# A change to a kernel

A Trainium2 kernel in raw Bass. Each change is traced through the code before it is run; then its result is given, and at the end why.

## The inputs

From the reference program:

~~~python
kernel_name = 'mk_gnn_preln_d4_gnn_r8_87cd6f'
~~~

The reference program's inputs, by name, type and shape:

~~~text
x: float32 [12500, 32]
src: int32 [200000]
dst: int32 [200000]
edge_attr_32: float32 [200000, 32]
edge_type_86: int32 [200000]
edge_weight: float32 [200000]
L0_gnn_W: float32 [32, 32]
L0_gnn_b: float32 [32]
L0_gnn_eps: float32 [1]
L1_gnn_weight: float32 [16, 32, 32]
L1_gnn_w_comp: float32 [86, 16]
L1_gnn_self_loop_weight: float32 [32, 32]
L1_gnn_A1_w: float32 [32, 32]
L1_gnn_A1_b: float32 [32]
L1_gnn_A2_w: float32 [32, 32]
L1_gnn_A2_b: float32 [32]
L1_gnn_rel_emb: float32 [86, 32]
L2_gnn_W: float32 [32, 32]
L2_gnn_b: float32 [32]
L3_gnn_W: float32 [32, 32]
L3_gnn_b: float32 [32]
~~~

## The kernel

This version passes the check below. Parts that the changes do not touch are left out, as marked.

~~~python
import concourse.bass as bass
from concourse import mybir
from contextlib import ExitStack
F32 = mybir.dt.float32
I32 = mybir.dt.int32
BF16 = mybir.dt.bfloat16
ALU = mybir.AluOpType
ACT = mybir.ActivationFunctionType
AX = mybir.AxisListType
P = 128
N_NODES, N_EDGES, D = 12500, 200000, 32
RELS, BASES = 86, 16
EPS = 1e-5
BLOCKS = -(-N_NODES // P)
LAST_NODES = N_NODES - (BLOCKS - 1) * P
TILES = -(-N_EDGES // P)
ROWCH = -(-TILES // P)
# ... lines 18 to 21 left out
EXN = BLOCKS - 1
EXW = -(-BLOCKS // WB) - 1
EXTRAS = EXN + EXW
LOTS, HB = 4, 4
BODY = LOTS * HB
STEPS_N = -(-(EXN + TILES) // BODY) * BODY
STEPS_W = -(-(TILES + EXW) // BODY) * BODY
# ... lines 29 to 31 left out
LAST_LOTS = -(-((TILES + EXW - 1) % BODY + 1) // HB)
C = tuple(n // BODY for n in (STEPS_W, STEPS_N, STEPS_W, STEPS_W))
BEFORE = tuple(sum(C[:l]) for l in range(5))
MAIN = (N_EDGES // P) // BODY
TAIL = STEPS_W - MAIN * BODY
P1_LOTS = -(-BLOCKS // 4)
FAR = float(1 << 20)
FEAT = BLOCKS * D
BANK = 512
GROUPS = -(-BLOCKS // 4)
BANKS = -(-FEAT // BANK)
# ... lines 43 to 49 stand in the diff
PASSES = ((0, (0, 0, 0, 1)), (1, (1, 1, 2, 2)))
AHEAD = 2
YC = BASES + D
def gnn(nc, x_in, src, dst, edge_attr, etype, weight, W0, b0, eps0, W1, wcomp, wself, A1, A1b, A2, A2b,
# ... lines 54 to 57 left out
    rowsD = nc.dram_tensor("edge_rows", (ROWCH * P, 4 * P), F32, kind="Internal").ap()
    stepsD = nc.dram_tensor("step_rows", (STEPS_N, 2 * P), BF16, kind="Internal").ap()
    windowN = nc.dram_tensor("step_window_narrow", (STEPS_N, 1), I32, kind="Internal").ap()
    windowW = nc.dram_tensor("step_window_wide", (STEPS_W, 1), I32, kind="Internal").ap()
    attrD = nc.dram_tensor("attr_tail", (TAIL * P, D), F32, kind="Internal").ap()
    ctx = ExitStack()
    with ctx:
        ctx.enter_context(nc.allow_non_contiguous_dma("small weights and window offsets"))
        def sb(name, shape, dt=F32):
            return ctx.enter_context(nc.sbuf_tensor(name, shape, dt))
        def sem(name):
            return ctx.enter_context(nc.semaphore(name))
# ... lines 70 to 78 left out
        tT = sb("tT", [P, GROUPS * P])
        tabs = sb("tabs", [P, 4, COLS])
        DLOC, BLK, WGT, SRC = range(4)
        srcT = tabs[:, SRC, :].bitcast(I32)
        node = sb("node", [P, COLS], BF16)
        lastT = sb("last", [P, 2, COLS], BF16)
        lastrow = sb("lastrow", [P, LOTS, HB, 2, WB], BF16)
# ... lines 86 to 100 stand in the diff
        part_i = sb("part_i", [P, 1], I32)
        part = sb("part", [P, 1])
        part1 = sb("part1", [P, 1])
        thr = sb("thr", [P, EXTRAS])
        ident = sb("ident", [P, P])
        identb = sb("identb", [P, P], BF16)
# ... lines 107 to 113 stand in the diff
        biasrow = sb("biasrow", [1, 3, D])
        bias1 = sb("bias1", [P, 2 * D])
        relc = sb("relc", [P, YC])
# ... lines 117 to 127 left out
        raw = region(4 * ROWCH * P, I32).rearrange("p (a c e) -> p a c e", a=4, c=ROWCH)
        rows = region(ROWCH * 4 * P).rearrange("p (c a e) -> p c a e", c=ROWCH, a=4)
        rloc = region(ROWCH * P).rearrange("p (c e) -> p c e", c=ROWCH)
        wloc = region(ROWCH * P).rearrange("p (c e) -> p c e", c=ROWCH)
        rbf = region(ROWCH * P, BF16).rearrange("p (c a e) -> p c a e", c=ROWCH, a=2)
# ... lines 133 to 137 left out
        tcol = region(16)
        tcoli = region(16, I32)
        firstw = region(4 * ROWCH).rearrange("p (a c) -> p a c", a=4)
# ... lines 141 to 147 stand in the diff
        used[0] = 0
        wmsg = arena[:, P * D:P * D + BODY * WB * D].rearrange("p (h u w f) -> p h u w f", h=LOTS, u=HB, w=WB)
        onehotb = arena[:, P * D + BODY * WB * D:P * D + BODY * (WB * D + P // 2)].bitcast(BF16).rearrange(
            "p (h u n) -> p h u n", h=LOTS, u=HB)
        g1 = region(LOTS * HB * ROW1).rearrange("p (h u f) -> p h u f", h=LOTS, u=HB)
        prods = [v.rearrange("p (u o b) -> p u o b", u=HB, o=D) for v in (region(HB * MSG), tT[:, 0:HB * MSG])]
# ... lines 154 to 159 left out
        coef = region(LOTS * HB * BASES).rearrange("p (h u b) -> p h u b", h=LOTS, u=HB)
# ... lines 161 to 169 left out
        ps = ctx.enter_context(nc.psum_tensor("ps", [P, 8 * BANK], F32))
        acc = ps[:, 0:FEAT]
        W7 = 7 * BANK
# ... lines 173 to 176 left out
        def parts_bank(g):
            at = (6 + g % 2) * BANK
# ... lines 179 to 182 left out
        loaded = sem("weights_loaded")
# ... lines 184 to 187 left out
        consts = sem("consts_ready")
# ... lines 189 to 191 left out
        wts_ready = sem("weights_ready")
# ... lines 193 to 215 left out
        h_ready = sem("h_ready")
# ... lines 217 to 220 left out
        t_ready = sem("t_ready")
# ... lines 222 to 235 left out
        partsT_copied = sem("transposed_parts_copied")
        p1_done = sem("node_products_done")
        p1_copied = sem("node_products_copied")
# ... lines 239 to 247 stand in the diff
        yc_done = lotwise("yc_done")
        yc_copied = sem("yc_copied")
        yprod_ready = pairwise("yprod_ready")
# ... lines 251 to 260 left out
        def _(sp):
# ... lines 262 to 282 left out
            at = N_EDGES - MAIN * BODY * P
            sp.dma_start(attrD[at:at + P - HALF, :], edge_attr[0:P - HALF, :]).then_inc(tail_ready, 16)
# ... lines 285 to 287 left out
            def put_table(l):
                for b in range(BANKS):
                    sp.wait_ge(h_ready, BANKS * l + b + 1)
# ... lines 291 to 312 left out
            sp.dma_start(st[0:EXN], xbf[EXW:EXTRAS]).then_inc(steps_out, 16)
            sp.dma_start(windowN[0:EXN], tcoli[EXW:EXTRAS, 5:6]).then_inc(steps_out, 16)
# ... lines 315 to 326 left out
            with sp.Fori(0, MAIN) as i:
                for k in range(LOTS):
                    sp.wait_ge(row_used[k], i + 1)
                    sp.dma_start(attr[:, k], edge_attr[bass.ds(i * (BODY * P) + k * (HB * P), HB * P), :]
                                 .rearrange("(u p) f -> p u f", p=P)).then_inc(attr_loaded[k], 16)
            sp.wait_ge(tail_ready, 4 * 16)
            with sp.Fori(0, C[0] - MAIN) as i:
                for k in range(LOTS):
# ... lines 335 to 341 stand in the diff
                b, e = 4 * m, min(4 * m + 4, BLOCKS)
# ... lines 343 to 351 stand in the diff
                    sp.dma_start(rowb[:, k].rearrange("p u a e -> p (u a e)"),
                                 stepsD[bass.ds(i * BODY + k * HB, HB), :].rearrange("s f -> (s f)")
                                 .partition_broadcast(P)).then_inc(steps_loaded[k], 16)
# ... lines 355 to 357 left out
            for b in range(BANKS):
                sp.wait_ge(added, 4 * BANKS + b + 1)
                w0, w1 = b * BLOCKS_IN, min((b + 1) * BLOCKS_IN, BLOCKS - 1)
# ... lines 361 to 363 left out
            sp.wait_ge(stored, (BANKS + 1) * 16)
        @block.gpsimd
        def _(pool):
            last = slice(FULL_CH, ROWCH)
# ... lines 368 to 377 left out
            pool.wait_ge(consts, 8)
            for j in range(4):
                q = slice(j * D, (j + 1) * D)
# ... lines 381 to 388 stand in the diff
            pool.dma_start(bias1[:, D:], A2b.partition_broadcast(P)).then_inc(loaded, 16)
            for k, b in enumerate((b0, b2, b3)):
                pool.dma_start(biasrow[:, k, :], b.rearrange("(a f) -> a f", a=1)).then_inc(loaded, 16)
            pool.dma_start(relc[0:RELS, 0:BASES], wcomp).then_inc(loaded, 16)
            pool.dma_start(relc[0:RELS, BASES:YC], relemb).then_inc(loaded, 16)
            pool.dma_start(opeps[:, :], eps0.partition_broadcast(P)).then_inc(loaded, 16)
            pool.wait_ge(extra_ready, 1)
            pool.wait_ge(rows_out, 32)
            pool.indirect_dma_start(out=xrow[0:EXTRAS].rearrange("p a e -> p (a e)"), out_offset=None, in_=rowsD,
                                    in_offset=bass.IndirectOffsetOnAxis(ap=tcoli[0:EXTRAS, 0:1], axis=0)
                                    ).then_inc(extra_rows, 16)
            halves = edge_attr.rearrange("(r e) f -> r (e f)", e=HALF)
            X = slice(0, EXW)
            for k in range(2):
                pool.indirect_dma_start(out=xattr[X, k * HALF * D:(k + 1) * HALF * D], out_offset=None, in_=halves,
                                        in_offset=bass.IndirectOffsetOnAxis(ap=tcoli[X, 1 + k:2 + k], axis=0)
                                        ).then_inc(extra_attr, 16)
            for l in range(4):
# ... lines 407 to 416 stand in the diff
                        pool.wait_ge((row_used, row_used, msg_ready, msg_ready)[l][k], n)
                        for u in range(HB):
                            pool.indirect_dma_start(
# ... lines 420 to 442 stand in the diff
            def columns(b):
                return slice(b * BANK, min((b + 1) * BANK, FEAT))
            def square(l, b):
                act.wait_ge(centered, BANKS * l + b + 1)
                nc.scalar.activation(tf[:, columns(b)], hf[:, columns(b)], ACT.Square).then_inc(squared, 1)
            def norm(l, done):
                for b in range(done, BANKS):
                    square(l, b)
                act.wait_ge(var_ready, l + 1)
                nc.scalar.activation(small[:, 2], small[:, 1], ACT.Sqrt).then_inc(std_ready, 1)
            norm(0, 0)
            act.wait_ge(ends_loaded, 9 * 16)
            nc.scalar.copy(rows[:, :, DST, :], raw[:, 0]).then_inc(rows_cast, 1)
            act.wait_ge(kinds_loaded, 6 * 16)
            nc.scalar.copy(rows[:, :, ETY, :], raw[:, 3]).then_inc(rows_cast, 1)
            nc.scalar.copy(rbf[:, :, 1, :], raw[:, 3]).then_inc(local_ready, 1)
            act.wait_ge(src_T, 1)
            for b in range(-(-ROWCH // 4)):
                at = b * BANK
# ... lines 462 to 470 left out
            for c in range(ROWCH + 1):
# ... lines 472 to 474 left out
                if c <= FULL_CH:
                    at = EXN + c * P
# ... lines 477 to 483 left out
            def transposes(q, b):
                w = min(BANK, GROUPS * P - b * BANK)
                rows_ = P if b < BANKS - 1 else 2 * D
                act.wait_ge(hT_done, BANKS * q + b + 1)
                nc.scalar.copy(tT[0:rows_, b * BANK:b * BANK + w], ps[0:rows_, b * BANK:b * BANK + w]
                               ).then_inc(hT_copied, 1)
            def linear(l, q):
                def sums(b):
                    nc.scalar.copy(tf[:, columns(b)], ps[:, columns(b)]).then_inc(t_ready, 1)
                if l:
                    for k in range(LOTS):
                        act.wait_ge(mm_done[k], BEFORE[l + 1] + 1)
                    sums(0)
                    sums(1)
                for b in range(BANKS):
                    transposes(q, b)
                    if l and b + 2 < BANKS:
                        sums(b + 2)
                    if l < 3 and b >= 3:
                        square(l + 1, b - 3)
                if l < 3:
                    norm(l + 1, BANKS - 3)
            def next_lot(l, i, k, end):
                if end and l != 1 and k >= LAST_LOTS:
                    act.wait_ge(idx_ready[k], BEFORE[l + 1])
# ... lines 509 to 515 left out
            def lots(l):
# ... lines 517 to 524 left out
            def high(b):
                w = slice(b * BLOCKS_IN, min((b + 1) * BLOCKS_IN, BLOCKS))
                act.wait_ge(h_ready, BANKS + b + 1)
# ... lines 528 to 536 left out
            def copy_parts(g):
                n = min(4, BLOCKS - 4 * g)
                act.wait_ge(partsT_done, g + 1)
                nc.scalar.copy(partsT[:, g % 6, 0:n], parts_bank(g)[:, 0:n]).then_inc(partsT_copied, 1)
# ... lines 541 to 545 left out
            for g in range(GROUPS):
                for b in range(4 * g, min(4 * g + 4, BLOCKS)):
# ... lines 548 to 550 left out
                    at = (b % 3) * 2 * BANK
                    nc.scalar.copy(trow[:, b % 16, 0:MSG // 2], ps[:, at:at + MSG // 2]).then_inc(p1_copied, 1)
# ... lines 553 to 557 left out
            def copy_yc(i, k):
                act.wait_ge(yc_done[k], i + 2)
                act.wait_ge(coef_ready[k // 2], i + 1)
                nc.scalar.copy(yc[:, k], ps7).then_inc(yc_copied, 1)
            def attention(i, p):
                act.wait_ge(score_ready[p], i + 1)
                w = slice(2 * p * HB, (2 * p + 2) * HB)
                nc.scalar.activation(att[:, w], score[:, w], ACT.Tanh, scale=float(D) ** -0.5).then_inc(att_ready[p], 1)
            def selector_distances(i, k):
                act.wait_ge(steps_loaded[k], i * 16 + 16)
                act.wait_ge(sel_ready[(k - 1) % LOTS], i + (1 if k == 0 else 2))
                nc.scalar.activation(off[:, :, :, :], rowb[:, k], ACT.Abs, scale=-1.0, bias=part[:, 0:1]
                                     ).then_inc(off_ready[k], 1)
            def selectors(i, k):
                act.wait_ge(off_ready[k], i + 1)
                act.wait_ge(yc_done[k], i + 1)
                nc.scalar.activation(nodeT[:, k], off[:, :, 0, :], ACT.Relu, scale=-1.0, bias=ones[:, 0:1]
# ... lines 575 to 587 stand in the diff
                    if k == 0:
                        next_lot(1, i, 0, end)
                    if k + 1 < LOTS:
                        next_lot(1, i, k + 1, end)
                    for u in range(HB):
                        last = nc.scalar.activation(away[:, u, :], iota[:, :], ACT.Abs, scale=-1.0,
                                                    bias=tabs[:, DLOC, bass.ds(i * BODY + (k * HB + u), 1)])
                    last.then_inc(away_ready[k], 1)
                    if ahead[4]:
                        selector_distances(*ahead[4])
                    act.wait_ge(away_ready[k], i + 1)
                    act.wait_ge(mm_done[k], i + (BEFORE[1] + 1))
                    nc.scalar.activation(onehot[:, k], away[:, :, :], ACT.Relu, scale=-1.0, bias=ones[:, 0:1]
                                         ).then_inc(onehot_ready[k], 1)
                    if ahead[4]:
                        selectors(*ahead[4])
                    if k % 2 == 1 and ahead[1]:
                        attention(ahead[1][0], ahead[1][1] // 2)
# ... lines 606 to 630 stand in the diff
            def step(ins):
                chain[0] += 1
                ins.then_inc(dve_chain, 1)
# ... lines 634 to 640 stand in the diff
            nc.vector.memset(padbf[:, 0:P], FAR).then_inc(consts, 1)
            nc.vector.memset(padbf[:, P:2 * P], 0.0).then_inc(consts, 1)
            nc.vector.memset(tcoli[:, 6:7], 0).then_inc(consts, 1)
            nc.vector.memset(tabs[:, WGT:, XW + EXW:COLS], 0.0)
            nc.vector.memset(tabs[:, BLK, XW + EXW:COLS], FAR)
            nc.vector.memset(tabs[:, DLOC, XW:STEPS_N], FAR)
# ... lines 647 to 654 stand in the diff
            step(cp(part[:, :], part_i[:, :]))
            nc.vector.tensor_scalar_add(part1[:, :], part[:, :], 1.0)
            ts(thr[:, 0:EXW], iota[:, 0:EXW], 1.0, float(WB * P), ALU.add, ALU.mult)
            step(ts(thr[:, EXW:EXTRAS], iota[:, 0:EXN], 1.0, float(P), ALU.add, ALU.mult))
            tf, hf, xf = (v[:, :, :].rearrange("p b f -> p (b f)") for v in (t, h, x))
            def columns(b):
                return slice(b * BANK, min((b + 1) * BANK, FEAT))
            def norm(l, residual):
                total_, var, std, r, a, b_ = (small[:, k] for k in range(6))
                stt = nc.vector.scalar_tensor_tensor
                def of(b):
                    w = slice(b * BLOCKS_IN, min((b + 1) * BLOCKS_IN, BLOCKS))
                    return w, lambda v: v[:, w].unsqueeze(2).to_broadcast([P, w.stop - w.start, D])
                for turn in range(BANKS + 3):
                    b = turn - 3
                    if b >= 0:
                        w, wide = of(b)
                        dve.wait_ge(squared, BANKS * l + b + 1)
                        last = nc.vector.reduce_sum(var[:, w], t[:, w, :], AX.X)
                    b = turn - 2
                    if 0 <= b < BANKS:
                        w, wide = of(b)
                        dve.wait_ge(mean_ready, BANKS * l + b + 1)
                        stt(h[:, w, :], wide(total_), -1.0 / D, x[:, w, :], ALU.mult, ALU.add).then_inc(centered, 1)
                    b = turn - 1
                    if 0 <= b < BANKS:
                        w, wide = of(b)
                        dve.wait_ge(added, BANKS * l + b + 1)
                        nc.vector.reduce_sum(total_[:, w], x[:, w, :], AX.X).then_inc(mean_ready, 1)
                    if turn < BANKS:
                        residual(turn).then_inc(added, 1)
                step(last)
                ts(var, var, 1.0 / D, EPS, ALU.mult, ALU.add).then_inc(var_ready, 1)
                dve.wait_ge(std_ready, l + 1)
                step(nc.vector.reciprocal(r, std))
                step(tt(a, r, r, ALU.mult))
                step(tt(b_, a, var, ALU.mult))
                step(ts(a, b_, -0.5, 1.5, ALU.mult, ALU.add))
                step(tt(b_, a, r, ALU.mult))
                dve.wait_ge(centered, BANKS * (l + 1))
                for b in range(BANKS):
                    w, wide = of(b)
                    stt(h[:, w, :], h[:, w, :], 0.0, wide(b_), ALU.max, ALU.mult).then_inc(h_ready, 1)
# ... lines 698 to 717 left out
            X = slice(0, EXTRAS)
# ... lines 719 to 728 left out
            step(tt(tcol[X, 5:6], tcol[X, 3:4], tcol[X, 4:5], ALU.add))
            nc.vector.tensor_single_scalar(tcoli[X, 5:6], tcol[X, 5:6], float(D) / P, ALU.mult)
            dve.wait_ge(rows_ready, 1)
            for a, blocks, to in ((0, 1, rloc), (2, WB, wloc)):
                nc.vector.tensor_single_scalar(firstw[:, a + 1, :], firstw[:, a, :], float(blocks * P), ALU.mult)
                step(nc.vector.tensor_single_scalar(firstwi[:, a + 1, :], firstw[:, a, :], float(blocks * D), ALU.mult))
                tt(to[:, :, :], rows[:, :, DST, :], firstw[:, a + 1, :].unsqueeze(2).to_broadcast([P, ROWCH, P]),
                   ALU.subtract)
            cp(rbf[:, :, 0, :], rloc[:, :, :]).then_inc(local_ready, 1)
            dve.wait_ge(local_ready, 2)
            dve.wait_ge(src_copied, 1)
            single = nc.vector.tensor_single_scalar
            main = slice(EXN, XW)
            step(cp(tmpi[:, 0, main], tabs[:, SRC, main]))
# ... lines 743 to 750 stand in the diff
                if k < 2:
                    step(tt(relrest[:, k, :], of, relparts[:, k, :], ALU.subtract))
                    of = relrest[:, k, :]
            dve.wait_ge(wts_T, 1)
            cp(wdiag[:, 0, :], ps[:, W7:W7 + P])
# ... lines 756 to 762 stand in the diff
            step(tt(tcol[X, 7:8], tcol[X, 6:7], tcol[X, 5:6], ALU.subtract))
            step(ts(xloc[X, :], xrow[X, DST, :], tcol[X, 7:8], None, ALU.add))
            cp(xbf[X, 0, :], xloc[X, :])
            cp(xbf[X, 1, :], xrow[X, ETY, :]).then_inc(xlocal_ready, 1)
            dve.wait_ge(wts_ready, 1)
            step(cp(wsplit[:, 0, :], wq[:, :]))
            step(tt(wrest, wq[:, :], wsplit[:, 0, :], ALU.subtract))
            step(cp(wsplit[:, 1, :], wrest))
            step(tt(wsplit[:, 2, :], wrest, wsplit[:, 1, :], ALU.subtract))
            for k, (_, of) in enumerate(PASSES):
                for j in range(4):
                    q = slice(j * D, (j + 1) * D)
                    last = cp(wparts[q, k, :], wsplit[q, of[j], :])
            step(last)
            dve.wait_ge(tabs_copied, ROWCH + 1)
# ... lines 778 to 797 left out
            def masks(l, i, k):
                dve.wait_ge(mm_done[k], i + (BEFORE[l] + 1))
# ... lines 800 to 806 left out
            def spread(k, rows_, factors):
                tt(wmsg[:, k], rows_[:, k].unsqueeze(2).to_broadcast([P, HB, WB, D]),
                   factors[:, k].unsqueeze(3).to_broadcast([P, HB, WB, D]), ALU.mult).then_inc(msg_ready[k], 1)
# ... lines 810 to 816 left out
            def body0(i, lots_):
                for k in range(lots_):
# ... lines 819 to 821 left out
                    tt(total[:, k], grow[:, k], attr[:, k], ALU.add).then_inc(row_used[k], 1)
# ... lines 823 to 836 left out
            def linear_residual(q, relu):
                def add(b):
                    w = columns(b)
                    dve.wait_ge(lin_done, BANKS * q + b + 1)
                    if relu:
                        return nc.vector.scalar_tensor_tensor(xf[:, w], ps[:, w], 0.0, xf[:, w], ALU.max, ALU.add)
                    return tt(xf[:, w], ps[:, w], xf[:, w], ALU.add)
                return add
            def scattered(l):
                for k in range(LOTS):
                    dve.wait_ge(mm_done[k], BEFORE[l + 1] + 1)
# ... lines 848 to 854 left out
            ts(selfi[:, :], selfv[:, :], -1.0, 0.0, ALU.add, ALU.max).then_inc(self_found, 1)
            for b in range(BANKS):
                w = columns(b)
                nc.vector.scalar_tensor_tensor(tf[:, w], hf[:, w], opeps[:, 0:1], acc[:, w], ALU.mult, ALU.add
                                               ).then_inc(t_ready, 1)
            norm(1, linear_residual(0, False))
            yf = y[:, :, :].rearrange("p b f -> p (b f)")
            def rest(b):
                w = slice(b * BLOCKS_IN, min((b + 1) * BLOCKS_IN, BLOCKS))
                dve.wait_ge(high_ready, b + 1)
                tt(r1[:, w, :], h[:, w, :], hparts[:, w, 0, :], ALU.subtract).then_inc(rest_ready, 1)
            def low(b):
                w = slice(b * BLOCKS_IN, min((b + 1) * BLOCKS_IN, BLOCKS))
                dve.wait_ge(mid_ready, b + 1)
                tt(hparts[:, w, 2, :], r1[:, w, :], hparts[:, w, 1, :], ALU.subtract).then_inc(parts_ready, 1)
# ... lines 870 to 873 left out
            for g in range(GROUPS):
                for b in range(4 * g, min(4 * g + 4, BLOCKS)):
                    at = (b % 3) * 2 * BANK + BANK
                    dve.wait_ge(p1_done, b + 1)
                    if b >= 16 and b % 4 == 0:
                        dve.wait_ge(p1_out[b // 4 % LOTS], 16 * (b // 16))
# ... lines 880 to 891 stand in the diff
                dve.wait_ge(yc_copied, i * LOTS + (2 * p + 3))
                if not first:
                    dve.wait_ge(score_ready[1 - p], i + p)
                tt(yprod[:, :, :], pair(p, g1)[:, :, MSG:ROW1], pair(p, yc)[:, :, BASES:YC], ALU.mult
# ... lines 896 to 900 left out
            def coefficients(i, p):
                dve.wait_ge(att_ready[p], i + 1)
                w = slice(2 * p * HB, (2 * p + 2) * HB)
                nc.vector.scalar_tensor_tensor(pair(p, coef), att[:, w].unsqueeze(2).to_broadcast([P, 2 * HB, BASES]),
                                               0.0, pair(p, yc)[:, :, 0:BASES], ALU.max, ALU.mult
                                               ).then_inc(coef_ready[p], 1)
            def products(i, k):
                dve.wait_ge(msg_ready[(k - 2) % LOTS], i + (BEFORE[1] + (1 if k < 2 else 2)))
                tt(prods[k % 2][:, :, :, :], g1[:, k, :, 0:MSG].rearrange("p u (o b) -> p u o b", o=D),
                   coef[:, k].unsqueeze(2).to_broadcast([P, HB, D, BASES]), ALU.mult).then_inc(row_used[k], 1)
            def messages(i, k):
                dve.wait_ge(row_used[k], i + (BEFORE[1] + 2))
                dve.wait_ge(mm_done[k], i + (BEFORE[1] + 1))
                nc.vector.reduce_sum(msg[:, k], prods[k % 2][:, :, :, :], AX.X).then_inc(msg_ready[k], 1)
            def body1(i, end):
                for k in (0, 2):
                    ahead = after(i, k, 2, end)
                    if ahead:
                        ahead = (ahead[0], ahead[1] // 2)
                    dve.wait_ge(coef_ready[k // 2], i + 2)
                    products(i, k)
                    products(i, k + 1)
                    if ahead:
                        score_terms(*ahead)
                        score_sum(*ahead)
                    messages(i, k)
                    if ahead:
                        coefficients(*ahead)
                    messages(i, k + 1)
            score_terms(0, 0, first=True)
            score_sum(0, 0)
            coefficients(0, 0)
            with dve.Fori(0, C[1] - 1) as i:
                body1(i, False)
# ... lines 935 to 945 stand in the diff
                    masks(2, i, k)
                    onehots(i, k, onehot)
                    dve.wait_ge(masked[k], i + (C[0] + 1))
                    tt(wmask[:, k], mask[:, k], per_edge(WGT, i, k), ALU.mult).then_inc(weighted[k], 1)
                    dve.wait_ge(gathered[2][k], i * 64 + 64)
# ... lines 951 to 957 stand in the diff
                    onehots(i, k, onehot)
                    dve.wait_ge(gathered[3][k], i * 64 + 64)
# ... lines 960 to 966 stand in the diff
        def _(pe):
            mm = nc.tensor.matmul
            pe.wait_ge(consts, 8)
            pe.wait_ge(ident_ready, 2)
            pe.wait_ge(before_ready, 1)
            for c in range(ROWCH):
                last = mm(ps[0:EXTRAS, 7 * BANK:7 * BANK + 1], before[:, c, :], ones[:, 0:1], start=(c == 0),
                          stop=(c == ROWCH - 1))
            last.then_inc(count_done, 1)
            pe.wait_ge(rows_ready, 1)
            for c in range(ROWCH):
                n = P if c < FULL_CH else TILES - FULL_CH * P
                last = nc.tensor.transpose(ps[:, c * P:c * P + n], rows[0:n, c, RSRC, :], ident[0:n, 0:n])
            last.then_inc(src_T, 1)
            pe.wait_ge(extra_ready, 1)
            pe.wait_ge(loaded, 36 * 16)
# ... lines 983 to 990 left out
            for c in range(ROWCH + 1):
# ... lines 992 to 1000 left out
                for a, v in of:
                    at = (c % 7) * BANK + a * P
                    last = nc.tensor.transpose(ps[:, at:at + n], v, ident[0:n, 0:n])
                last.then_inc(tabs_T, 1)
            pe.wait_ge(tabs_copied, ROWCH + 1)
            pe.wait_ge(wts_ready, 1)
            pe.wait_ge(window_loaded, 16)
            def clear():
                for b in range(BANKS):
                    mm(ps[:, b * BANK:(b + 1) * BANK], zeros[0:1, 0:P], zeros[0:1, :], start=True, stop=True,
                       skip_group_check=True)
# ... lines 1012 to 1016 left out
            def scatter(l, i, k, w, of):
                pe.wait_ge(msg_ready[k], i + (BEFORE[l] + 2))
                for u in range(HB):
                    rhs = of[:, k, u] if l == 1 else of[:, k, u].rearrange("p w f -> p (w f)")
                    last = mm(ps[:, bass.ds(w[u], rhs.shape[-1])], onehot[:, k, u, :], rhs, start=False, stop=True,
                              skip_group_check=True)
# ... lines 1023 to 1027 left out
            def scatters(l):
                with pe.Fori(0, C[l] - 1) as i:
                    w = windows(i, BODY)
                    for k in range(LOTS):
                        scatter(l, i, k, w[k * HB:], wmsg)
                w = windows(C[l] - 1, LAST_LOTS * HB)
                for k in range(LAST_LOTS):
                    scatter(l, C[l] - 1, k, w[k * HB:], wmsg)
            def transposes(of, b):
                for g in range(4 * b, min(4 * b + 4, GROUPS)):
                    n = min(P, FEAT - g * P)
                    last = nc.tensor.transpose(ps[0:n, g * P:(g + 1) * P], of[:, g * P:g * P + n], ident[:, :])
                last.then_inc(hT_done, 1)
            tf, hf = (v[:, :, :].rearrange("p b f -> p (b f)") for v in (t, h))
# ... lines 1042 to 1056 stand in the diff
                                  start=False, stop=True, skip_group_check=True)
                    last.then_inc(lin_done, 1)
            clear()
            scatters(0)
            linear(0, 0, 0)
            def transpose_parts(g):
                four = range(4 * g, min(4 * g + 4, BLOCKS))
                pe.wait_ge(parts_ready, four[-1] // BLOCKS_IN + 1)
                for b in four:
                    for k, (first, _) in enumerate(PASSES):
                        last = nc.tensor.transpose(parts_bank(g)[:, b % 4, k, :],
                                                   hparts[:, b, first:first + 4, :].rearrange("p a f -> p (a f)"),
# ... lines 1069 to 1072 left out
            for g in range(GROUPS):
                pe.wait_ge(partsT_copied, g + 1)
                for b in range(4 * g, min(4 * g + 4, BLOCKS)):
# ... lines 1076 to 1078 left out
                    at = (b % 3) * 2 * BANK
                    for k in range(2):
                        lhsT = partsT[:, g % 6, b % 4, k, :]
                        mm(ps[:, at:at + MSG // 2], lhsT, wparts[:, k, 0:MSG // 2], start=(k == 0), stop=(k == 1))
                        last = mm(ps[:, at + BANK:at + BANK + PROD - MSG // 2], lhsT, wparts[:, k, MSG // 2:],
                                  start=(k == 0), stop=(k == 1))
                    last.then_inc(p1_done, 1)
                if g + AHEAD < GROUPS:
# ... lines 1087 to 1093 stand in the diff
                pe.wait_ge(yc_copied, n)
                for u in range(HB):
                    for part_ in range(3):
                        mm(ps7[:, u, :], relT[:, k, u, :], relparts[:, part_, :], start=(part_ == 0), stop=False,
                           skip_group_check=True)
                    last = mm(ps7[:, u, BASES:YC], nodeT[:, k, u, :], yf[:, bass.ds(w[u], D)], start=False, stop=True,
                              skip_group_check=True)
                last.then_inc(yc_done[k], 1)
            yf = tf
            def body1(i, end):
                w = windows(i, BODY if end else BODY + LOTS * HB)
                for k in range(LOTS):
                    if after(i, k, LOTS, end):
                        edge_terms(*after(i, k, LOTS, end), w[(k + LOTS) * HB:], i * LOTS + (k + LOTS + 1))
                    pe.wait_ge(onehot_ready[k], i + 1)
                    scatter(1, i, k, w[k * HB:], msg)
# ... lines 1110 to 1113 left out
            with pe.Fori(0, C[1] - 1) as i:
                body1(i, False)
            body1(C[1] - 1, True)
            pe.wait_ge(added, 3 * BANKS)
# ... lines 1118 to 1128 stand in the diff
def kernel(**inputs):
    import numpy as _np
    import concourse.bacc as _bacc
# ... lines 1132 to 1143 left out
~~~

## The check

Each version is built for the chip and then run in the instruction-level simulator with its race detector on. The run must end, and the outputs must be finite and agree with the reference within bounds. A version can fail by a data race, a semaphore race, a deadlock, NaN or inf, wrong values, a read of memory that it has not written, or a refusal by the build. The simulator fills memory that was never written with NaN and refuses most reads of bytes that still belong to an earlier tile.

## Change 1, to the kernel above

~~~diff
--- before.py
+++ after.py
@@ -43,7 +43,7 @@
 BLOCKS_IN = BANK // D
 MSG = D * BASES
 ROW1 = MSG + D
-PROD = MSG + 3 * D
+PROD = MSG + 2 * D
 WINW = -(-BLOCKS // WB)
 ID0, ID = WINW * WB * D, 2 * WB
 ORDER = (0, 1, 2, 0, 1)
@@ -86,15 +86,13 @@
         selfv = sb("selfv", [P, WINW * WB])
         has_edge = sb("has_edge", [P, WINW * WB])
         selfi = sb("selfi", [P, WINW * WB], I32)
-        selfidx = sb("selfidx", [P, 1], I32)
-        selfrow = sb("selfrow", [P, D])
         RSRC, DST, RWGT, ETY = range(4)
         window = sb("window", [1, STEPS_N], I32)
-        onehot = sb("onehot", [P, LOTS, HB, P])
-        msg = sb("msg", [P, LOTS, HB, D])
-        attr = sb("attr", [P, LOTS, HB, D])
-        grow = sb("grow", [P, LOTS, HB, D])
-        total = sb("total", [P, LOTS, HB, D])
+        lanes = sb("lanes", [P, BODY * (P + 4 * D)])
+        onehot = lanes[:, 0:BODY * P].rearrange("p (h u n) -> p h u n", h=LOTS, u=HB)
+        msg, attr, grow, total = (lanes[:, BODY * (P + a * D):BODY * (P + (a + 1) * D)].rearrange(
+            "p (h u f) -> p h u f", h=LOTS, u=HB) for a in range(4))
+        selfrows = lanes[:, 0:FEAT].rearrange("p (b f) -> p b f", b=BLOCKS)
         idx = sb("idx", [P, LOTS, HB], I32)
         iota_i = sb("iota_i", [P, P], I32)
         iota = sb("iota", [P, P])
@@ -107,7 +105,7 @@
         zeros = sb("zeros", [1, BANK])
         ones = sb("ones", [P, P])
         nat = sb("nat", [P, 2, P])
-        wdiag = sb("wdiag", [P, 3, P])
+        wdiag = sb("wdiag", [P, 4, P])
         anat = sb("anat", [D, 2, 4, D])
         wq = sb("wq", [P, PROD])
         wparts = sb("wparts", [P, 2, PROD], BF16)
@@ -141,7 +139,7 @@
         firstwi = region(4 * ROWCH, I32).rearrange("p (a c) -> p a c", a=4)
         tmpi = arena[:, P * D:P * D + 2 * COLS].bitcast(I32).rearrange("p (a s) -> p a s", a=2)
         before = tT[:, 0:ROWCH * EXTRAS].rearrange("p (c w) -> p c w", c=ROWCH)
-        wnat = tT[:, ROWCH * EXTRAS:ROWCH * EXTRAS + (BASES + 1) * D].rearrange("p (b o) -> p b o", b=BASES + 1)
+        wnat = tT[:, ROWCH * EXTRAS:ROWCH * EXTRAS + MSG].rearrange("p (b o) -> p b o", b=BASES)
         tflat = t[:, :, :].rearrange("p b f -> p (b f)")
         wrest, wsplit = tflat[:, 0:PROD], tflat[:, PROD:4 * PROD].bitcast(BF16)[:, 0:3 * PROD].rearrange(
             "p (a f) -> p a f", a=3)
@@ -239,9 +237,8 @@
         p1_biased = sem("node_products_copied_by_vector")
         self_out = sem("self_loop_table_written")
         self_found = sem("last_rows_found")
-        self_idx_ready = sem("self_idx_ready")
         self_gathered = sem("self_gathered")
-        self_used = sem("self_used")
+        self_masked = sem("self_masked")
         p1_out = lotwise("node_products_written")
         steps_loaded = lotwise("step_rows_loaded")
         sel_ready = lotwise("selectors_ready")
@@ -335,7 +332,10 @@
                     sp.wait_ge(row_used[k], i + (MAIN + 1))
                     sp.dma_start(attr[:, k], attrD[bass.ds(i * (BODY * P) + k * (HB * P), HB * P), :]
                                  .rearrange("(u p) f -> p u f", p=P)).then_inc(attr_loaded[k], 16)
-            sp.wait_ge(h_ready, 2 * BANKS)
+            for b in range(BANKS):
+                sp.wait_ge(h_ready, BANKS + b + 1)
+                w = slice(b * BLOCKS_IN, min((b + 1) * BLOCKS_IN, BLOCKS))
+                sp.dma_start(selfD.rearrange("(p b) f -> p b f", p=P)[:, w, :], h[:, w, :]).then_inc(self_out, 16)
             put_windows(windowN)
             t1 = tableD[1].rearrange("(p b) f -> p b f", p=P)
             for m in range(P1_LOTS):
@@ -343,9 +343,6 @@
                 sp.wait_ge(p1_copied, e)
                 sp.wait_ge(p1_biased, e)
                 sp.dma_start(t1[:, b:e, :], trow[:, b % 16:b % 16 + e - b, :]).then_inc(p1_out[m % LOTS], 16)
-                if e % BLOCKS_IN == 0 or e == BLOCKS:
-                    w = slice((e - 1) // BLOCKS_IN * BLOCKS_IN, e)
-                    sp.dma_start(selfD.rearrange("(p b) f -> p b f", p=P)[:, w, :], h[:, w, :]).then_inc(self_out, 16)
             with sp.Fori(0, C[1]) as i:
                 for k in range(LOTS):
                     sp.wait_ge(sel_ready[k], i + 1)
@@ -381,8 +378,8 @@
                 pool.dma_start(nat[q, 0, q], W0).then_inc(loaded, 16)
                 pool.dma_start(nat[q, 1, q], W3).then_inc(loaded, 16)
                 pool.dma_start(wdiag[q, 1, q], W2).then_inc(loaded, 16)
-                pool.dma_start(wnat[q, 0:BASES, :], W1.rearrange("b i o -> i b o")).then_inc(loaded, 16)
-                pool.dma_start(wnat[q, BASES, :], wself).then_inc(loaded, 16)
+                pool.dma_start(wnat[q, :, :], W1.rearrange("b i o -> i b o")).then_inc(loaded, 16)
+                pool.dma_start(wdiag[q, 3, q], wself).then_inc(loaded, 16)
                 pool.dma_start(anat[:, 0, j, :], A1).then_inc(loaded, 16)
                 pool.dma_start(anat[:, 1, j, :], A2).then_inc(loaded, 16)
             pool.dma_start(bias1[:, 0:D], A1b.partition_broadcast(P)).then_inc(loaded, 16)
@@ -407,10 +404,17 @@
                 to = g1 if l == 1 else grow
                 written = (table_out[l], BANKS * 16)
                 if l == 1:
+                    pool.wait_ge(self_found, 1)
+                    pool.wait_ge(self_out, BANKS * 16)
+                    for b in range(BLOCKS):
+                        pool.indirect_dma_start(
+                            out=selfrows[:, b, :], out_offset=None, in_=selfD,
+                            in_offset=bass.IndirectOffsetOnAxis(ap=selfi[:, b:b + 1], axis=0)
+                        ).then_inc(self_gathered, 16)
                     for k in range(LOTS):
                         written = (p1_out[k], 16 * ((P1_LOTS - 1 - k) // LOTS + 1))
                         pool.wait_ge(*written)
-                def body(n, self_loop, lots=LOTS):
+                def body(n, lots=LOTS):
                     for k in range(lots):
                         pool.wait_ge(written[0], written[1])
                         pool.wait_ge(idx_ready[k], n)
@@ -420,23 +424,10 @@
                                 out=to[:, k, u, :], out_offset=None, in_=tableD[l],
                                 in_offset=bass.IndirectOffsetOnAxis(ap=idx[:, k, u:u + 1], axis=0)
                             ).then_inc(gathered[l][k], 16)
-                    if self_loop:
-                        pool.wait_ge(self_out, BANKS * 16)
-                        pool.wait_ge(self_idx_ready, n)
-                        pool.wait_ge(self_used, n)
-                        pool.indirect_dma_start(
-                            out=selfrow[:, :], out_offset=None, in_=selfD,
-                            in_offset=bass.IndirectOffsetOnAxis(ap=selfidx[:, 0:1], axis=0)
-                        ).then_inc(self_gathered, 16)
-                first = BEFORE[l] + 1
-                if l == 1:
-                    with pool.Fori(first, first + BLOCKS) as n:
-                        body(n, True)
-                    first += BLOCKS
-                with pool.Fori(first, BEFORE[l + 1] + (1 if l == 1 else 0)) as n:
-                    body(n, False)
+                with pool.Fori(BEFORE[l] + 1, BEFORE[l + 1] + (1 if l == 1 else 0)) as n:
+                    body(n)
                 if l != 1:
-                    body(BEFORE[l + 1], False, LAST_LOTS)
+                    body(BEFORE[l + 1], LAST_LOTS)
         @block.scalar
         def _(act):
             tf, hf, xf = (v[:, :, :].rearrange("p b f -> p (b f)") for v in (t, h, x))
@@ -575,13 +566,6 @@
                                      ).then_inc(node_sel_ready[k], 1)
                 nc.scalar.activation(relT[:, k], off[:, :, 1, :], ACT.Relu, scale=-1.0, bias=ones[:, 0:1]
                                      ).then_inc(sel_ready[k], 1)
-            def self_lot(i):
-                nc.scalar.copy(selfidx[:, :], selfi[:, bass.ds(i, 1)]).then_inc(self_idx_ready, 1)
-            def self_loop(i):
-                act.wait_ge(self_gathered, i * 16 + 16)
-                nc.scalar.activation(h[:, bass.ds(i, 1), :], selfrow[:, :].unsqueeze(1), ACT.Identity,
-                                     scale=has_edge[:, bass.ds(i, 1)]).then_inc(self_used, 1)
-                self_lot(i + 1)
             def body1(i, end):
                 for k in range(LOTS):
                     ahead = [after(i, k, n, end) for n in range(5)]
@@ -606,25 +590,22 @@
                     if ahead[3]:
                         copy_yc(*ahead[3])
                     act.wait_ge(onehot_ready[k], i + 1)
+            for b in range(BANKS):
+                transposes(1, b)
             for k in range(4):
                 selector_distances(0, k)
                 selectors(0, k)
             for k in range(3):
                 copy_yc(0, k)
             attention(0, 0)
-            act.wait_ge(self_found, 1)
-            self_lot(0)
-            with act.Fori(0, BLOCKS) as i:
-                body1(i, False)
-                self_loop(i)
-            with act.Fori(BLOCKS, C[1] - 1) as i:
+            with act.Fori(0, C[1] - 1) as i:
                 body1(i, False)
             body1(C[1] - 1, True)
             norm(2, 0)
             lots(2)
-            linear(2, 1)
+            linear(2, 2)
             lots(3)
-            linear(3, 2)
+            linear(3, 3)
         @block.vector
         def _(dve):
             chain = [0]
@@ -634,7 +615,7 @@
                 dve.wait_ge(dve_chain, chain[0])
             tt, ts, cp = nc.vector.tensor_tensor, nc.vector.tensor_scalar, nc.vector.tensor_copy
             nc.vector.memset(nat[:, :, :], 0.0).then_inc(consts, 1)
-            nc.vector.memset(wdiag[:, 1, :], 0.0).then_inc(consts, 1)
+            nc.vector.memset(wdiag[:, :, :], 0.0).then_inc(consts, 1)
             nc.vector.memset(relc[:, :], 0.0).then_inc(consts, 1)
             nc.vector.memset(zeros[:, :], 0.0).then_inc(consts, 1)
             nc.vector.memset(ones[:, :], 1.0).then_inc(consts, 1)
@@ -647,8 +628,6 @@
             free = [s[k] for s in (row_used, msg_ready, mm_done, sel_ready, yc_done) for k in range(LOTS)] + coef_ready + [yc_copied]
             for n, s in enumerate(free):
                 nc.vector.memset(msg[:, 0, 0, n:n + 1], 0.0).then_inc(s, 1)
-            nc.vector.memset(msg[:, 0, 1, 0:1], 0.0).then_inc(self_idx_ready, BEFORE[1])
-            nc.vector.memset(msg[:, 0, 1, 1:2], 0.0).then_inc(self_used, BEFORE[1] + 1)
             dve.wait_ge(pads_set, 6)
             cp(iota[:, :], iota_i[:, :])
             cp(iota_ps, iota_i[:, :])
@@ -743,8 +722,7 @@
             single(srcT[:, main], tmpi[:, 0, main], 1, ALU.arith_shift_right).then_inc(tabs_ready, 1)
             dve.wait_ge(loaded, 36 * 16)
             step(nc.vector.tensor_scalar_add(opeps[:, :], opeps[:, :], 1.0))
-            cp(wq[:, 0:MSG].rearrange("p (o b) -> p o b", o=D), wnat[:, 0:BASES, :].rearrange("p b o -> p o b"))
-            cp(wq[:, MSG + D:MSG + 2 * D], wnat[:, BASES, :])
+            cp(wq[:, 0:MSG].rearrange("p (o b) -> p o b", o=D), wnat[:, :, :].rearrange("p b o -> p o b"))
             of = relc[:, :]
             for k in range(3):
                 step(cp(relparts[:, k, :], of))
@@ -756,7 +734,7 @@
             cp(wdiag[:, 2, :], ps[:, W7 + P:W7 + 2 * P])
             cp(identb[:, :], ident[:, :])
             cp(wq[:, MSG:MSG + D], ps[:, W7 + 2 * P:W7 + 2 * P + D])
-            cp(wq[:, MSG + 2 * D:PROD], ps[:, W7 + 2 * P + D:W7 + 2 * P + 2 * D]).then_inc(wts_ready, 1)
+            cp(wq[:, MSG + D:PROD], ps[:, W7 + 2 * P + D:W7 + 2 * P + 2 * D]).then_inc(wts_ready, 1)
             dve.wait_ge(extra_rows, 16)
             step(tt(tcol[X, 6:7], xrow[X, DST, 0:1], tcol[X, 5:6], ALU.is_ge))
             step(nc.vector.tensor_single_scalar(tcol[X, 6:7], tcol[X, 6:7], FAR, ALU.mult))
@@ -880,12 +858,16 @@
                     cp(trow[:, b % 16, MSG // 2:MSG], ps[:, at:at + MSG // 2])
                     at += MSG // 2
                     tt(trow[:, b % 16, MSG:ROW1], ps[:, at:at + D], bias1[:, 0:D], ALU.add)
-                    cp(h[:, b, :], ps[:, at + D:at + 2 * D])
-                    tt(yf[:, b * D:(b + 1) * D], ps[:, at + 2 * D:at + 3 * D], bias1[:, D:2 * D], ALU.add
+                    tt(yf[:, b * D:(b + 1) * D], ps[:, at + D:at + 2 * D], bias1[:, D:2 * D], ALU.add
                        ).then_inc(p1_biased, 1)
                 b = g // 4 + 2
                 if b < BANKS and g % 4 < 2:
                     (rest, low)[g % 4](b)
+            for b in range(BANKS):
+                w = slice(b * BLOCKS_IN, min((b + 1) * BLOCKS_IN, BLOCKS))
+                dve.wait_ge(self_gathered, 16 * w.stop)
+                tt(selfrows[:, w, :], selfrows[:, w, :], has_edge[:, w].unsqueeze(2).to_broadcast(
+                    [P, w.stop - w.start, D]), ALU.mult).then_inc(self_masked, 1)
             def score_terms(i, p, first=False):
                 for k in (2 * p, 2 * p + 1):
                     dve.wait_ge(gathered[1][k], i * 64 + 64)
@@ -935,11 +917,9 @@
             body1(C[1] - 1, True)
             scattered(1)
             step(cp(iota_ps, iota[:, :]))
-            dve.wait_ge(self_used, BEFORE[1] + 1 + BLOCKS)
             def add_self(b):
                 w = columns(b)
-                step(tt(hf[:, w], acc[:, w], hf[:, w], ALU.add))
-                return nc.vector.scalar_tensor_tensor(xf[:, w], hf[:, w], 0.0, xf[:, w], ALU.max, ALU.add)
+                return nc.vector.scalar_tensor_tensor(xf[:, w], acc[:, w], 0.0, xf[:, w], ALU.max, ALU.add)
             norm(2, add_self)
             def body2(i, lots_):
                 for k in range(lots_):
@@ -951,7 +931,7 @@
                     dve.wait_ge(weighted[k], i + 1)
                     spread(k, grow, wmask)
             wide_layer(2, body2)
-            norm(3, linear_residual(1, True))
+            norm(3, linear_residual(2, True))
             def body3(i, lots_):
                 for k in range(lots_):
                     masks(3, i, k)
@@ -960,7 +940,7 @@
                     dve.wait_ge(masked[k], i + (C[0] + C[2] + 1))
                     spread(k, grow, mask)
             wide_layer(3, body3)
-            last_add = linear_residual(2, False)
+            last_add = linear_residual(3, False)
             for b in range(BANKS):
                 last_add(b).then_inc(added, 1)
         @block.tensor
@@ -1042,15 +1022,23 @@
             def linear(q, w, bias):
                 for turn in range(BANKS + 1):
                     if turn < BANKS:
-                        pe.wait_ge(t_ready, BANKS * q + turn + 1)
-                        transposes(tf, turn)
+                        if bias is None:
+                            pe.wait_ge(self_masked, turn + 1)
+                        else:
+                            pe.wait_ge(t_ready, BANKS * (q if q < 2 else q - 1) + turn + 1)
+                        transposes(selfrows.rearrange("p b f -> p (b f)") if bias is None else tf, turn)
                     b = turn - 1
                     if b < 0:
                         continue
                     n = min(BANK, FEAT - b * BANK)
                     pe.wait_ge(hT_copied, BANKS * q + b + 1)
-                    mm(ps[:, b * BANK:b * BANK + n], ones[0:1, :], biasrow[:, bias, :].unsqueeze(1).to_broadcast([1, n // D, D]), start=True, stop=False,
-                       skip_group_check=True)
+                    if bias is None:
+                        mm(ps[:, b * BANK:(b + 1) * BANK], zeros[0:1, 0:P], zeros[0:1, :], start=True, stop=False,
+                           skip_group_check=True)
+                    else:
+                        mm(ps[:, b * BANK:b * BANK + n], ones[0:1, :],
+                           biasrow[:, bias, :].unsqueeze(1).to_broadcast([1, n // D, D]), start=True, stop=False,
+                           skip_group_check=True)
                     for g in range(4 * b, min(4 * b + 4, GROUPS)):
                         m = min(P, FEAT - g * P)
                         last = mm(ps[:, g * P:g * P + m], tT[0:m, g * P:(g + 1) * P], wdiag[0:m, w, 0:m],
@@ -1087,7 +1075,7 @@
                     transpose_parts(g + AHEAD)
             pe.wait_ge(p1_copied, BLOCKS)
             pe.wait_ge(p1_biased, BLOCKS)
-            clear()
+            linear(1, 3, None)
             def edge_terms(i, k, w, n):
                 pe.wait_ge(node_sel_ready[k], i + 1)
                 pe.wait_ge(sel_ready[k], i + 2)
@@ -1118,11 +1106,11 @@
             clear()
             pe.wait_ge(window_loaded, 48)
             scatters(2)
-            linear(1, 1, 1)
+            linear(2, 1, 1)
             pe.wait_ge(added, 4 * BANKS)
             clear()
             scatters(3)
-            linear(2, 2, 2)
+            linear(3, 2, 2)
 _INS = ['x', 'src', 'dst', 'edge_attr_32', 'edge_type_86', 'edge_weight', 'L0_gnn_W', 'L0_gnn_b', 'L0_gnn_eps',
         'L1_gnn_weight', 'L1_gnn_w_comp', 'L1_gnn_self_loop_weight', 'L1_gnn_A1_w', 'L1_gnn_A1_b', 'L1_gnn_A2_w',
         'L1_gnn_A2_b', 'L1_gnn_rel_emb', 'L2_gnn_W', 'L2_gnn_b', 'L3_gnn_W', 'L3_gnn_b']
~~~

### Trace

1. Hunks in order.
- PROD becomes MSG+2D, narrowing `wq`, `wparts`, `wrest` and `wsplit`.
- `selfidx` and `selfrow` go. `lanes` holds `onehot`, `msg`, `attr`, `grow`, `total`; `selfrows` aliases `lanes[:, 0:FEAT]`.
- `wdiag` gains slot 3 and `wnat` loses its wself block.
- Semaphores `self_idx_ready` and `self_used` go; `self_masked` comes.
- SP writes `selfD` from `h` before the product table.
- Pool loads wself into `wdiag[q, 3, q]`, and issues 98 gathers into `selfrows` before layer 1.
- ACT drops `self_loop` and adds `transposes(1, b)`; later q values rise by one.
- Vector memsets all of `wdiag`, masks `selfrows` by `has_edge`, and simplifies `add_self`.
- PE runs `linear(1, 3, None)` in place of `clear()`; later linears are renumbered.

2. Sizes. BLOCKS = 98, FEAT = 3136, BANKS = 7, GROUPS = 25, BODY = 16. `lanes` is 16*(128+128) = 4096 columns: `onehot` 0:2048, `msg` 2048:2560, `attr` 2560:3072, `grow` 3072:3584, `total` 3584:4096. `selfrows` 0:3136 covers `onehot`, `msg`, `attr` and 64 columns of `grow`. The five parts equal the removed allocations, so growth is only one `wdiag` slot of 512 bytes, less `selfidx` and `selfrow`.

3. Weights. PROD = 544. The right PSUM half is 544-256 = 288 columns: 256 products, D at `at`, D at `at + D`. The copies `wq[:, MSG:MSG + D]` and `wq[:, MSG + D:PROD]` fill exactly 64 columns, matching the reads `ps[:, at:at + D]` and `ps[:, at + D:at + 2 * D]`. The DMA count per j is unchanged, so 36 still holds. `wdiag` is cleared before `consts` reaches 8, which Pool waits for. Sound.

4. Does the PE renumbering agree? `linear(0)` uses t_ready 1..7, `linear(1)` uses self_masked 1..7, `linear(2)` uses 7*1+1..14, `linear(3)` 15..21. ACT uses hT_done 7*q+b+1 for q = 0, 1, 2, 3. Vector waits lin_done at q = 0, 2, 3. All four groups agree.

5. PSUM in `linear(1)`. PE has waited `p1_copied, BLOCKS` and `p1_biased, BLOCKS`. Transposes of bank b are copied out by ACT before `pe.wait_ge(hT_copied, BANKS * q + b + 1)` lets the zero matmul overwrite the bank with start=True. It writes all 512 columns on all partitions, so under the PSUM page of the Trainium skill the bits are cleared and then set there; wdiag matmuls and layer 1 scatters, start=False, accumulate. Adding masked rows times wself into `acc` replaces the old sum acc+h, and ReLU follows. The arithmetic agrees.

6. Can layer 1 overwrite `selfrows` or `tT` early? ACT writes `onehot` only in `body1`, after its own waits on hT_done up to 14, so PE has read all seven banks. Vector writes `msg` and `prods[1]` in `tT` only after coefficients, which need yc_done; PE issues `edge_terms` after `linear(1)`, and the TensorE page says matmuls complete in order. That suspicion ends here.

7. Deadlock? SP writes selfD after h_ready 8..14. Pool waits self_found, which Vector raises before norm(1), then self_out 112. SP continues with `trow` writes independently, so Vector finishes its product loop and reaches self_gathered. PE then gets self_masked and ACT gets hT_done. No cycle. `h` is not rewritten until norm(2), after the gathers have landed.

8. Is `attr` idle when the gathers land? SP loads all four lots in every trip of `Fori(0, C[0] - MAIN)`, while Pool and PE use LAST_LOTS in the final trip. If LAST_LOTS is below 4, an `attr` load for a spare lot has no printed consumer. WB and the body0 wait lines are left out, so this stays a possible overlap and not a settled one.

9. The mask waits. Pool issues without pause:
`for b in range(BLOCKS): ... ap=selfi[:, b:b + 1] ... ).then_inc(self_gathered, 16)`
with no gate between trips, so up to 98 DMAs are in flight on one semaphore. Vector waits in parts:
`dve.wait_ge(self_gathered, 16 * w.stop)`.
For b = 0, w = 0:16 and the threshold is 256; for b = 3, w = 48:64 and it is 1024; for b = 6, w = 96:98 and it is 1568.

10. Which increments can meet 256? Each gather raises the count by up to 16 from engines finishing independently. If 15 engines have served 17 gathers, they contribute 255; with one lagging engine having served one gather, the count is 256 while gathers 1..15 each lack that engine's share. Rows of `selfrows[:, 0:16]` can then still be unwritten when `tt(selfrows[:, w, :], ...)` reads and overwrites them. The Trainium skill's DMA page describes exactly this: two DMAs in flight sharing one semaphore can pass the earlier threshold, and the remedy is one semaphore per slot.

11. Is there a second wait that closes it? Vector's other waits before the mask are p1 ones, unrelated to these gathers. Only the b = 6 threshold equals the total of 1568; the six before it are intermediate. Elsewhere the printed multi-DMA waits take a whole batch: `i * 64 + 64` for four gathers held by row_used or msg_ready, `BANKS * 16` for self_out, `36 * 16` for loaded. Writes awaited singly have lotwise semaphores, such as `p1_out[m % LOTS]`. The self_gathered pattern is not closed.

12. Weighing. Weight layout, numbering, PSUM use and reuse of `lanes` by layer 1 hold up. The spare `attr` load rests partly on lines left out. The fault fully on the printed lines is the intermediate wait on `self_gathered`, present in the program on every schedule, which increments of later gathers can satisfy. A semaphore race is the likeliest report; a data race on `selfrows` or `attr` is the next likeliest.

Verdict before the run: it fails with a semaphore race (chance of passing: 27 in 100).

### Result

The version failed with a semaphore race.

~~~text
SemaphoreRace: DVE (I-3046) waits for semaphore $199 self_gathered >= 256, which can be met by Pool (I-531) (incremented it to 16), Pool (I-534) (incremented it to 32), Pool (I-537) (incremented it to 48), Pool (I-540) (incremented it to 64), Pool (I-543) (incremented it to 80), Pool (I-546) (incremented it to 96), Pool (I-549) (incremented it to 112), Pool (I-552) (incremented it to 128), Pool (I-555) (incremented it to 144), Pool (I-558) (incremented it to 160), Pool (I-561) (incremented it to 176), Pool (I-564) (incremented it to 192), Pool (I-567) (incremented it to 208), Pool (I-570) (incremented it to 224), Pool (I-573) (incremented it to 240), Pool (I-576) (incremented it to 256) and also by Pool (I-777) (incremented it to 1328), Pool (I-780) (incremented it to 1344), Pool (I-783) (incremented it to 1360), Pool (I-786) (incremented it to 1376), Pool (I-789) (incremented it to 1392
~~~

## Trying a fix

Step 10 found this fault: Vector's `self_gathered >= 256` counts the first sixteen gathers, while Pool (I-777) onward can also feed it; the message is cut after 1392. A repair needs the full 1568. Step 8's likely spare `attr` load, which `selfrows` overlaps, also gets a wait on `attr_loaded`.

~~~diff
--- before.py
+++ after.py
@@ -406,4 +406,6 @@
                 if l == 1:
                     pool.wait_ge(self_found, 1)
+                    for k in range(LOTS):
+                        pool.wait_ge(attr_loaded[k], 16 * C[0])
                     pool.wait_ge(self_out, BANKS * 16)
                     for b in range(BLOCKS):
@@ -866,5 +868,5 @@
             for b in range(BANKS):
                 w = slice(b * BLOCKS_IN, min((b + 1) * BLOCKS_IN, BLOCKS))
-                dve.wait_ge(self_gathered, 16 * w.stop)
+                dve.wait_ge(self_gathered, 16 * BLOCKS)
                 tt(selfrows[:, w, :], selfrows[:, w, :], has_edge[:, w].unsqueeze(2).to_broadcast(
                     [P, w.stop - w.start, D]), ALU.mult).then_inc(self_masked, 1)
~~~

The threshold 1568 equals all 98 gathers, so no increment lies outside the wait and every masked row has landed. SP issues one `attr` load per lot in each of C[0] trips, before its layer 1 work, so the Pool wait should end and order spare loads before the gathers. The risks are a left-out increment of `attr_loaded` and an ordering in the shared `lanes` that rests on unprinted lines. Both look smaller than the closed races. Chance of passing: 80 in 100.

The patched version passed the check.

The run confirms that a wait for 1568, the total of the 98 gathers, cures the semaphore race in the simulator; nothing was run on a chip. It adds more order than needed: bank 0 is masked only after the last gather, so that overlap goes, where one semaphore per bank would keep it. So "A repair needs the full 1568" was too strong: a wait for all the gathers on a bank's own semaphore would also do. The `attr_loaded` wait rests on a guess at left-out lines; step 8 called that overlap possible, not likely.

## Why change 1 failed

The deciding rule is on the Trainium skill's DMA page: the engines that carry a DMA finish independently, so when DMAs in flight share a semaphore, a later one's early completions can fill an earlier one's threshold. Before the change, `pool.wait_ge(self_used, n)` kept one gather in flight. A chip could be harmed too: that page reports stale data on trn2 from this pattern in one test program. This kernel was not run there.

The trace in hindsight. The forecast was right. Steps 9 and 10 decided it, and the count 15 × 17 + 1 = 256 recounts correctly.
Step 2 is false in "growth is only one `wdiag` slot of 512 bytes, less `selfidx` and `selfrow`": PROD falls by 32, which also takes 128 bytes per partition off each of `wq` and `wparts`, so the growth is smaller still.
Step 3 is false in "544-256 = 288 columns" and in "PROD = 544". PROD is 512 + 64 = 576, so the right half is 320 columns: 256 products and two groups of 32. Its layout conclusion holds.
Step 11 is false in "Writes awaited singly have lotwise semaphores": `dve.wait_ge(extra_rows, 16)` awaits one gather on a semaphore without a lot index. Its "Vector's other waits before the mask are p1 ones" is false too: the product loop also calls `rest` and `low`, which wait on `high_ready` and `mid_ready`. Neither counts these gathers, so its conclusion holds.
Step 8 rests on left-out lines, WB and the body0 waits. The patched version puts a wait on `attr_loaded` before the gathers, so its run does not settle whether that overlap was a fault.

To carry over. When several DMAs can be in flight on one semaphore, check each wait against every increment that it does not count. Such an increment is safe if it is ordered after the wait, or after the increments that the wait counts; if it is ordered after neither, the threshold does not show which transfers landed.
